# A change to a kernel

A Trainium2 kernel in raw Bass. Each change is traced through the code before it is run; then its result is given, and at the end why.

## The inputs

From the reference program:

~~~python
kernel_name = 'mk_adj_preln_d1_adj_256_27af99'
~~~

The reference program's inputs, by name, type and shape:

~~~text
x: float32 [32, 512, 256]
adj: float32 [32, 512, 512]
L0_gnn_w_se: float32 [3, 256]
L0_gnn_b_se: float32 [3]
L0_gnn_conv1_w: float32 [256, 256, 1]
L0_gnn_bn1_g: float32 [256]
L0_gnn_bn1_b: float32 [256]
L0_gnn_bn1_m: float32 [256]
L0_gnn_bn1_v: float32 [256]
L0_gnn_conv2_w: float32 [256, 256, 17]
L0_gnn_bn2_g: float32 [256]
L0_gnn_bn2_b: float32 [256]
L0_gnn_bn2_m: float32 [256]
L0_gnn_bn2_v: float32 [256]
L0_gnn_w_msg: float32 [256, 256]
L0_gnn_b_msg: float32 [256]
L0_gnn_w_ih: float32 [768, 512]
L0_gnn_b_ih: float32 [768]
L0_gnn_w_hh: float32 [768, 256]
L0_gnn_b_hh: float32 [768]
~~~

## The kernel

This version passes the check below. Parts that the changes do not touch are left out, as marked.

~~~python
from contextlib import ExitStack
import concourse.bass as bass
import numpy as np
from concourse import mybir
DT = mybir.dt
F32, F16, F32R, I32 = DT.float32, DT.float16, DT.float32r, DT.int32
ALU = mybir.AluOpType
ACT = mybir.ActivationFunctionType
AX = mybir.AxisListType
P = 128
B, N, D = 32, 512, 256
KD = D // P
NB = N // P
# ... lines 14 to 16 left out
TAPS, PAD = 17, 8
G = 8
NGROUP = B // G
# ... lines 20 to 22 left out
QB = 4
# ... lines 24 to 26 left out
W_TOP = 14
# ... lines 28 to 31 left out
NLEAF = 27
NALL = NLEAF * NGROUP
FIVE_TAPS = (0, 1, 3, 4)
LEAF_TAPS = [3 if p // 3 in FIVE_TAPS and p % 3 < 2 else 2 for p in range(NLEAF)]
# ... lines 36 to 39 left out
XRING, WRING, KRING = 4, 3, 4
RING_WORDS = [2 * taps * KD * D for taps in (3, 3, 2)]
WT_ROW = RING_WORDS[0]
# ... lines 43 to 63 left out
def carve(room, start, shape, dtype=F32):
    size = int(np.prod(shape)) // (2 if dtype == F16 else 1)
    names = "abcde"[:len(shape)]
    flat = room[:, start:start + size]
    if dtype != F32:
        flat = flat.bitcast(dtype)
# ... lines 70 to 103 left out
def count(index, per, k=0):
    base, off = index
    return base * per + (off * per + k)
def wait(eng, sem, value):
    if isinstance(value, int) and value <= 0:
        return
    eng.wait_ge(sem, value)
# ... lines 111 to 116 left out
def power_scale(eng, link, biggest, power, scale, inverse, top):
    link(eng.tensor_scalar(biggest, biggest, TINY, None, ALU.max))
    link(eng.tensor_scalar(power.bitcast(I32), biggest.bitcast(I32), EXPO, None, ALU.bitwise_and))
    link(eng.reciprocal(scale, power))
    link(eng.tensor_scalar(scale, scale, float(2.0 ** top), None, ALU.mult))
    link(eng.tensor_scalar(inverse, power, float(2.0 ** -top), None, ALU.mult))
# ... lines 123 to 128 left out
    before = sum(c < p for c in COMMON)
# ... lines 130 to 133 left out
def convolution_phase(nc, io, scratch, shared):
    ident, h_scratch, taps_dram = shared["ident"], shared["h_scratch"], shared["taps"]
    by_group = scratch.rearrange("(r g) k p n -> r k p g n", g=G)
    h_by_batch = h_scratch.rearrange("b k p n -> b p k n")
    ctx = ExitStack()
    with ctx:
        sb = lambda name, shape, dt=F32: ctx.enter_context(nc.sbuf_tensor(name, shape, dt))
        sem = lambda name: ctx.enter_context(nc.semaphore(name))
# ... lines 142 to 160 left out
        x_of = lambda j: first_x[j] if j < G else xa[j % 2]
        h32_of = lambda j: first_h32[j % 2] if j < G else h32
        hh_of = lambda j: first_hh[j % XRING] if j < G else hh
        hl_of = lambda j: first_hl[j % XRING] if j < G else hl
# ... lines 165 to 167 left out
        w1h, w1l = (sb(n, [P, KD, D], F16) for n in ("w1h", "w1l"))
        halves = carve_all(yroom[1], TAP_HALVES)
        spare = carve_all(shared["spare"], SPARE)
        even, pair, odd, gbc, last_tap = halves["even"], halves["pair"], spare["odd"], spare["gbc"], spare["last"]
        conv1_scale, conv1_bias, conv2_scale, conv2_bias = (sb(n, [P, KD]) for n in (
            "conv1_scale", "conv1_bias", "conv2_scale", "conv2_bias"))
        bst = sb("bst", [P, NB, 6])
# ... lines 175 to 184 stand in the diff
        pad_ready, bst_ready, mv_ready, ve_ready, rt_ready, ln_step, ln_ready = map(sem, (
            "pad_ready", "bst_ready", "mv_ready", "ve_ready", "rt_ready", "ln_step", "ln_ready"))
        hrow_ready, turn_ready, h32_ready, hh_ready, hl_ready = map(sem, (
            "hrow_ready", "turn_ready", "h32_ready", "hh_ready", "hl_ready"))
        h_stored = [sem(f"h_stored{i}") for i in range(2)]
        c1_ready, y1_ready, diff_ready, ch_ready, cl_ready = map(sem, (
            "c1_ready", "y1_ready", "diff_ready", "ch_ready", "cl_ready"))
        prod_ready, vector_took, scalar_took, mixed, low_mixed, fin_ready = map(sem, (
            "prod_ready", "vector_took", "scalar_took", "mixed", "low_mixed", "fin_ready"))
        tap_summed, tap_high, tap_rest = map(sem, ("tap_summed", "tap_high", "tap_rest"))
        tap_out = [sem(f"tap_out{i}") for i in range(WRING)]
        tap_in = [sem(f"tap_in{i}") for i in range(WRING)]
        stored = shared["stored"]
        def sp_load(sp, j):
            if j >= G:
                sp.wait_ge(turn_ready, KD * (j - 1))
                sp.sem_inc(loading, 1)
            sp.dma_start(x_of(j)[:, :, :], io["x"][batch_of(j), :, :].rearrange("(j p) d -> p j d", p=P))\
                .then_inc(first_x_in[j] if j < G else x_in[j % 2], 16)
        def x_arrived(eng, j):
            if j < G:
                eng.wait_ge(first_x_in[j], 16)
            else:
                eng.wait_ge(x_in[j % 2], 16 * ((j - G) // 2 + 1))
        def dve_stats(dve, j):
            x_arrived(dve, j)
            for i in range(NB):
                nc.vector.bn_stats(bst[:, i, :], x_of(j)[:, i, :]).then_inc(bst_ready, 1)
# ... lines 213 to 217 left out
            nc.vector.tensor_scalar(ve[:, :], mv[:, :, 1], EPS, H_SCALE ** -2, ALU.add, ALU.mult).then_inc(ve_ready, 1)
        def act_root(act, j):
            act.wait_ge(ve_ready, j + 1)
            nc.scalar.activation(rt[:, :], ve[:, :], ACT.Sqrt).then_inc(rt_ready, 1)
        LN_STEPS = 4
        def dve_norm(dve, j):
            dve.wait_ge(rt_ready, j + 1)
            wait(dve, hrow_ready, NB * (j - 1))
            k = [0]
            def step(ins):
                k[0] += 1
                ins.then_inc(ln_step, 1)
# ... lines 230 to 234 left out
            step(nc.vector.scalar_tensor_tensor(out=ln[j % 2][:, 0, :], in0=nt[:, :], scalar=1.5, in1=r0[:, :],
                                                op0=ALU.add, op1=ALU.mult))
            nc.vector.scalar_tensor_tensor(out=ln[j % 2][:, 1, :], in0=mv[:, :, 0], scalar=-1.0,
                                           in1=ln[j % 2][:, 0, :], op0=ALU.mult, op1=ALU.mult).then_inc(ln_ready, 1)
        def act_rows(act, j):
            act.wait_ge(ln_ready, j + 1)
            for i in range(NB):
# ... lines 242 to 260 stand in the diff
                nc.scalar.activation(to[:, c, :], turn[c][:, :, :].rearrange("p j r -> p (j r)"), ACT.Copy)\
# ... lines 262 to 268 stand in the diff
            eng.wait_ge(h_stored[1], 16 * (G // 2))
        def dve_split(dve, j):
            dve.wait_ge(hh_ready, j + 1)
            nc.vector.tensor_tensor(hl_of(j)[:, :, :], h32_of(j)[:, :, :], hh_of(j)[:, :, :], ALU.subtract).then_inc(hl_ready, 1)
        def pe_conv1(pe, j):
            pe.wait_ge(hl_ready, j + 1)
            for ob in range(KD):
                wait(pe, y1_ready, KD * (j - 1) + ob + 1)
                pairs = [(w, h, k) for k in range(KD) for w, h in ((w1h, hh_of(j)), (w1h, hl_of(j)), (w1l, hh_of(j)))]
                for i, (w, h, k) in enumerate(pairs):
                    last = nc.tensor.matmul(c1p[ob][:, :, :].rearrange("p r c -> p (r c)"),
                                            w[:, k, ob * P:(ob + 1) * P], h[:, k, :],
                                            start=(i == 0), stop=(i == len(pairs) - 1))
                last.then_inc(c1_ready, 1)
        def act_y_out(act, j):
# ... lines 284 to 286 left out
            for ob in range(KD):
                act.wait_ge(c1_ready, KD * j + ob + 1)
# ... lines 289 to 292 left out
        def pool_pads(pool, g, of):
# ... lines 294 to 296 left out
            for w in (0, EW - 1):
                last = nc.gpsimd.memset(ys[g % 2][:, of, :, :, w * QB:(w + 1) * QB], 0.0)
            last.then_inc(pad_ready, 1)
# ... lines 300 to 307 left out
        def act_high(act, leaf):
            g, p = divmod(leaf, NLEAF)
            wait(act, prod_ready, 2 * (leaf - XRING + 1))
            if p == 0:
                act.wait_ge(y1_ready, KD * G * (g + 1))
            else:
                act.wait_ge(diff_ready, ND * g + DIFF0[p + 1])
            nc.scalar.activation(chs[:, leaf % XRING, :, leaf_span(p)], source(leaf), ACT.Copy).then_inc(ch_ready, 1)
# ... lines 316 to 320 left out
        def differences(dve, leaf):
            g, p = divmod(leaf, NLEAF)
            y = yrows[g % 2]
            w, h, f = slice(0, KW), slice(0, KW - QB), slice(QB, KW)
            d = ND * g + DIFF0[p]
            halves = lambda c: y[:, :, c::4, :].rearrange("p g e w -> p e g w")
            def difference(out, a, b):
                nonlocal d
                wait(dve, diff_ready, d)
                nc.vector.tensor_tensor(out, a, b, ALU.subtract).then_inc(diff_ready, 1)
                d += 1
            if p == 1:
                dve.wait_ge(y1_ready, KD * G * (g + 1))
            if p % 3:
                wait(dve, cl_ready, leaf - 2)
                n = leaf_span(p)
                s = halves(3) if p < 3 else (db if p in (10, 11, 19, 20) else mix)[:, :, :, :]
                if p % 3 == 1:
                    difference(third[:, 0, :, n], s[:, 0, :, n], s[:, 1, :, n])
                else:
                    difference(third[:, 1, :, n], s[:, 0, :, f], s[:, 1, :, n])
                return
            reader = {3: 24 - NLEAF, 6: 3, 9: 18 - NLEAF, 12: 6, 15: 12, 18: 9, 21: 15, 24: 21}.get(p)
            if reader is not None:
                wait(dve, cl_ready, NLEAF * g + reader + 1)
            if leaf == 3:
                dve.wait_ge(h_stored[1], 16 * (G // 2))
            if p == 3:
                difference(mix[:, :, :, :], halves(1), halves(3))
            elif p == 6:
                difference(mix[:, 0, :, w], y[:, :, 5, w], y[:, :, 3, w])
                difference(mix[:, 1, :, h], y[:, :, 1, f], y[:, :, 7, h])
            elif p == 9:
                difference(da[:, :, :, :], halves(0), halves(1))
                difference(db[:, :, :, :], halves(2), halves(3))
            elif p == 12:
                difference(mix[:, :, :, :], da[:, :, :, :], db[:, :, :, :])
            elif p in (15, 24):
                difference(mix[:, 0, :, w], da[:, 1, :, w], db[:, 0, :, w])
                difference(mix[:, 1, :, h], da[:, 0, :, f], db[:, 1, :, h])
            elif p == 18:
                difference(da[:, :, :, :], halves(2), halves(1))
                difference(db[:, 0, :, w], y[:, :, 4, w], y[:, :, 3, w])
                difference(db[:, 1, :, h], y[:, :, 0, f], y[:, :, 7, h])
            elif p == 21:
                difference(mix[:, :, :, h], da[:, :, :, h], db[:, :, :, h])
        bank = lambda leaf, ob: kp[(2 * leaf + ob) % KRING][:, :, :].rearrange("p g r -> p (g r)")
        def pe_product(pe, leaf):
            g, p = divmod(leaf, NLEAF)
            taps = LEAF_TAPS[p]
# ... lines 371 to 377 left out
            for ob in range(KD):
# ... lines 379 to 385 left out
                for i, (w, x, t, k) in enumerate(steps):
                    last = nc.tensor.matmul(kp[(2 * leaf + ob) % KRING][:, :, :], w[:, t, k, ob * P:(ob + 1) * P],
# ... lines 388 to 464 left out
        def tap_views(p):
            s, k = divmod(p, 3)
            table, off, by = {0: (gbc, 0, 1), 1: (pair, 0, 2), 2: (pair, 1, 2), 3: (gbc, 0, 1), 4: (even, 0, 2),
# ... lines 468 to 471 left out
        def dve_tap_sum(dve, p):
            firsts, seconds = tap_views(p)
            if p in (9, 18):
                dve.wait_ge(tap_rest, p - 6)
                t = even if p == 9 else odd
                nc.vector.tensor_tensor(gbc[:, :, :], t[:, 0::2, :], t[:, 1::2, :], ALU.add).then_inc(gbc_ready, 1)
            if p // 3 in (0, 3, 6):
                dve.wait_ge(gbc_ready, p // 9 + 1)
            wait(dve, tap_rest, p - 2)
            nc.vector.tensor_tensor(tap_sum[:, :, :], firsts, seconds, ALU.add).then_inc(tap_summed, 1)
# ... lines 482 to 485 left out
        def act_tap_high(act, p):
            act.wait_ge(s["w2_scaled"], 1)
            act.wait_ge(gbc_ready, 1 + (p >= 9) + (p >= 18))
            act.wait_ge(tap_summed, p // 3 + 1)
            wait(act, prod_ready, 2 * (p - WRING + 1))
            if p >= WRING:
                act.wait_ge(tap_out[p % WRING], 16 * (p // WRING))
            wh, _ = weights(p)
            for t, n, view in tap_sources(p):
                last = nc.scalar.activation(wh[:, t:t + n, :, :].rearrange("p t k d -> p t (k d)"), view, ACT.Copy,
                                            scale=w2scale[:, 0:1])
            last.then_inc(tap_high, 1)
        def dve_tap_rest(dve, p):
            dve.wait_ge(tap_high, p + 1)
            wh, wl = weights(p)
            for t, n, view in tap_sources(p):
                h, o = (w[:, t:t + n, :, :].rearrange("p t k d -> p t (k d)") for w in (wh, wl))
                last = nc.vector.scalar_tensor_tensor(out=o, in0=view, scalar=w2scale[:, 0:1], in1=h,
                                                      op0=ALU.mult, op1=ALU.subtract)
            last.then_inc(tap_rest, 1)
# ... lines 506 to 509 left out
        def sp_tap_load(sp, leaf):
# ... lines 511 to 513 left out
            sp.wait_ge(tap_out[p % WRING], 16 * (NLEAF // WRING))
            sp.dma_start(ring_row(leaf % WRING)[:, 0:n], taps_dram[p, :, 0:n]).then_inc(tap_in[leaf % WRING], 16)
        gbc_ready, scales_ready, conv1_ready = sem("gbc_ready"), sem("scales_ready"), sem("conv1_ready")
        tap_squares = carve(work_room, 0, (8 * KD * D,))[0]
        tables = [(even, slice(0, 8)), (odd, slice(8, 16)), (last_tap, slice(16, TAPS))]
        flat_table = lambda t: t[:, :, :].rearrange("p t n -> p (t n)") if t is not last_tap else t[:, :]
        early = ring_row(WRING - 1).bitcast(F32)
        raw1, at = carve(early, 0, (KD, D))
        ones, at = carve(early, at, (P,))
# ... lines 523 to 528 stand in the diff
        veps, root, bn, work = (sb(n, [P, 2, KD]) for n in ("veps2", "root2", "bn2", "work2"))
        ymax, ypow, yscale, yinv, cpow, cb_max, w2sum, w2norm, w2big, w2pow, w2scale, w2inv = (sb(n, [P, 1]) for n in (
            "ymax", "ypow", "yscale", "yinv", "cpow", "cb_max", "w2sum", "w2norm", "w2big", "w2pow", "w2scale", "w2inv"))
# ... lines 532 to 540 stand in the diff
        raw_ih = gw["raw_ih"]
        raws = carve_all(shared["side"], RAW_GATES)
        raw_hh, raw_m, raw_s, wm_all = (raws[n] for n in "raw_hh raw_m raw_s wm_all".split())
# ... lines 544 to 548 left out
        (small_in, big_in, s_cleared, s_in, v_in, g_step, g_scaled, g_turned, g_high, g_rest, wm_ready, wm_out,
         wm_in) = map(sem, ("small_in", "big_in", "s_cleared", "s_in", "v_in", "g_step", "g_scaled",
# ... lines 551 to 567 left out
        def batches(g, p, at):
            return [G * (g + 1) + q for q in range(G) if g + 1 < NGROUP and at(g, q) == p]
        loads_x = lambda g, p: batches(g, p, lambda g, q: max(0, first_turn(g, q) - 3))
        stats = lambda g, p: batches(g, p, lambda g, q: first_turn(g, q) - 1)
        h_outs = lambda g, p: batches(g, p, lambda g, q: first_turn(g, q) + 1)
        y_outs = lambda g, p: batches(g, p, lambda g, q: first_conv1(g, q) + 1)
# ... lines 574 to 595 stand in the diff
                for ob in range(KD):
                    sp.wait_ge(stored[ob], 16 * LAST)
                all_h_stored(sp)
                sp.wait_ge(c1_ready, KD * B)
                sp.dma_start(raw_ih[:, :, :].rearrange("p (g f) i -> p g (f i)", f=KD), pairs(io["w_ih"])).then_inc(big_in, 16)
                sp.dma_start(raw_hh[:, :, :].rearrange("p (g f) i -> p g (f i)", f=KD), pairs(io["w_hh"])).then_inc(small_in, 16)
                sp.dma_start(raw_m[:, :, :], io["w_msg"].rearrange("(o p) i -> p o i", p=P)).then_inc(small_in, 16)
                sp.dma_start(gw["rows"][:, :], io["rows"]).then_inc(small_in, 16)
                sp.wait_ge(s_cleared, 2)
                for r in S_ROWS:
# ... lines 606 to 614 stand in the diff
                if g == LAST and p == 3:
                    gate_loads()
                if g == LAST and p == 15:
                    sp.wait_ge(tap_rest, NLEAF)
                    sp.dma_start(shared["first"]["h_next"][:, :, :], paired(h_scratch, 0)).then_inc(shared["h_in"], 16)
                    load_adjacency(sp, io, 0, shared["first"]["adj0"], shared["adj_in0"])
        @block.gpsimd
        def _(pool):
            bounds = shared["bounds"]
            def message_bound():
                with nc.allow_non_contiguous_dma(reason="a vector is turned into a row"):
                    pool.wait_ge(wm_ready, 1)
# ... lines 627 to 638 stand in the diff
                    pool.wait_ge(tap_rest, p + 1 if p == 8 else 18)
                    pool_pads(pool, 1, slice(1, 2) if p == 8 else slice(0, 1))
                if 0 < g < LAST and p == 5:
                    pool_pads(pool, g + 1, slice(0, HB))
                if g == LAST and p == 4:
                    with nc.allow_non_contiguous_dma(reason="small vectors"):
                        for vector, name in ((vih, "b_ih"), (vhh, "b_hh")):
                            pool.dma_start(vector[:, :].rearrange("p (g f) -> p g f", f=KD),
                                           io[name].rearrange("(g p f) -> p g f", p=P, f=KD)).then_inc(v_in, 16)
                        pool.wait_ge(s_cleared, 2)
                        for r in S_ROWS:
                            pool.dma_start(gw["s_bias"][r:r + 3, :], io["b_se"].rearrange("(p a) -> p a", a=1)).then_inc(v_in, 16)
                if g == LAST and p == 5:
# ... lines 652 to 669 stand in the diff
                act.wait_ge(s[f"raw2_in{i}"], 16)
# ... lines 671 to 695 stand in the diff
                sources, high_part, _ = chunks[u]
                act.wait_ge(g_turned, u + 1)
                nc.scalar.activation(high_part, g_bank[u % 4][:, 0:len(sources), :], ACT.Copy).then_inc(g_high, 1)
            for leaf in range(NALL + 2):
                g, p = divmod(leaf, NLEAF)
                if 0 < leaf <= NALL and (leaf - 1) % NLEAF in COMMON:
# ... lines 702 to 708 stand in the diff
                if leaf >= 2 and (leaf - 2) % NLEAF in FINISHED:
                    act_finish(act, leaf - 2)
                for j in h_outs(g, p):
                    act_h_out(act, j)
                for j in y_outs(g, p):
                    act_y_out(act, j)
                for j in stats(g, p):
                    act_rows(act, j)
                if g == LAST:
# ... lines 718 to 720 left out
                    if p == 25:
                        first = shared["first"]
                        act.wait_ge(shared["h_in"], 16)
                        nc.scalar.activation(first["hh20"][:, :, :], first["h_next"][:, :, :], ACT.Copy)\
                            .then_inc(shared["hh_ready"], 1)
# ... lines 726 to 728 left out
        def _(dve):
            v = nc.vector
            steps = [0, 0]
            def link(ins):
                steps[0] += 1
                ins.then_inc(s["dve_step"], 1)
                dve.wait_ge(s["dve_step"], steps[0])
            def glink(ins):
                steps[1] += 1
# ... lines 738 to 753 stand in the diff
            def tap_norm_diagonal():
                dve.wait_ge(s["w2_rooted"], 1)
                dve.wait_ge(s["id_in"], 16)
                v.tensor_scalar(wdiag[:, :], ident[:, :], w2norm[:, 0:1], None, ALU.mult).then_inc(s["wdiag_ready"], 1)
            def tap_scale():
                dve.wait_ge(s["norm_spread"], 1)
                link(v.tensor_reduce(w2big[:, :], norm_row, AX.X, ALU.max))
                power_scale(v, link, w2big[:, :], w2pow[:, :], w2scale[:, :], w2inv[:, :], W2_TOP)
                v.sem_inc(s["w2_scaled"], 1)
# ... lines 763 to 769 stand in the diff
                    dve.wait_ge(s["w1_high"], u + 1)
                    v.tensor_tensor(w1l[:, :, u * P:(u + 1) * P], wt_bank[u][:, 0:KD, :], w1h[:, :, u * P:(u + 1) * P],
                                    ALU.subtract).then_inc(s["w1_rest"], 1)
            def batch_norm_scales():
# ... lines 774 to 779 left out
                dve.wait_ge(s["norm_ready"], 1)
                link(v.tensor_tensor(bound[:, :], small["norm"][:, :], small["w1inv"][:, :], ALU.mult))
# ... lines 782 to 796 left out
                link(v.tensor_tensor(t1[:, :], bn[:, 0, :], small["w1inv"][:, :], ALU.mult))
                v.tensor_scalar(conv1_scale[:, :], t1[:, :], yscale[:, 0:1], float(2.0 ** -H_TOP),
                                ALU.mult, ALU.mult).then_inc(conv1_ready, 1)
            def output_bound():
                link(v.scalar_tensor_tensor(out=t1[:, :], in0=bn[:, 1, :], scalar=-1.0, in1=bn[:, 1, :],
                                            op0=ALU.mult, op1=ALU.max))
                link(v.tensor_scalar(small["cbound"][:, :], t1[:, :], w2big[:, 0:1], None, ALU.mult))
                link(v.scalar_tensor_tensor(out=t1[:, :], in0=conv2_bias[:, :], scalar=-1.0, in1=conv2_bias[:, :],
                                            op0=ALU.mult, op1=ALU.max))
                cb = small["cbound"][:, :]
                link(v.tensor_scalar(cb, cb, ymax[:, 0:1], 6.0 * P, ALU.mult, ALU.mult))
# ... lines 808 to 813 stand in the diff
                if i + 1 < G:
                    dve_stats(dve, i + 1)
# ... lines 816 to 846 stand in the diff
                link(v.tensor_scalar(conv2_scale[:, :], t1[:, :], yinv[:, 0:1], None, ALU.mult))
                dve.wait_ge(s["cb_in"], 16)
                link(v.tensor_reduce(cb_max[:, :], cb_all[:, :], AX.X, ALU.max))
                power_scale(v, link, cb_max[:, :], cpow[:, :], gw["xc_scale"][:, :], gw["xc_inv"][:, :], W_TOP)
                v.tensor_scalar(gw["xc_h"][:, :], gw["xc_scale"][:, :], 1.0 / H_SCALE, None, ALU.mult)
                v.tensor_scalar(conv2_bias[:, :], conv2_bias[:, :], gw["xc_scale"][:, 0:1], None, ALU.mult)
                v.tensor_scalar(conv2_scale[:, :], conv2_scale[:, :], gw["xc_scale"][:, 0:1], None, ALU.mult)\
                    .then_inc(scales_ready, 1)
            def gate_clear():
                all_h_stored(dve)
                dve.wait_ge(c1_ready, KD * B)
                v.memset(raw_s[:, :], 0.0).then_inc(s_cleared, 1)
                v.memset(gw["s_bias"][:, :], 0.0).then_inc(s_cleared, 1)
            def gate_max():
# ... lines 861 to 863 left out
                v.tensor_reduce(wmax[:, 0:NHH], raw_hh[:, :, :], AX.X, ALU.max, apply_absolute_value=True)
                dve.wait_ge(s_in, 16 * len(S_ROWS))
                glink(v.tensor_reduce(wmax[:, NS - 1:NS], raw_s[:, :], AX.X, ALU.max, apply_absolute_value=True))
            def gate_input_max():
                dve.wait_ge(big_in, 16)
                v.tensor_reduce(cmax[:, :], raw_ih[:, :, 0:D], AX.X, ALU.max, apply_absolute_value=True)
                glink(v.tensor_reduce(nmax[:, :], raw_ih[:, :, D:2 * D], AX.X, ALU.max, apply_absolute_value=True))
# ... lines 871 to 876 stand in the diff
                glink(v.scalar_tensor_tensor(out=spare_row, in0=msg_bias[:, 0, :], scalar=-1.0, in1=msg_bias[:, 0, :],
                                             op0=ALU.mult, op1=ALU.max))
                glink(v.scalar_tensor_tensor(out=spare_row, in0=row, scalar=16.25 * 16, in1=spare_row,
                                             op0=ALU.mult, op1=ALU.add))
                glink(v.tensor_reduce(mb_max[:, :], spare_row, AX.X, ALU.max))
                power_scale(v, glink, mb_max[:, :], mb_pow[:, :], mscale[:, :], minv[:, :], W_TOP)
# ... lines 883 to 906 left out
            def gate_input_scaled(lo, hi):
                for o in range(lo, hi):
                    v.tensor_scalar(raw_ih[:, o, 0:D], raw_ih[:, o, 0:D], cscale[:, o:o + 1], None, ALU.mult)
                    last = v.tensor_scalar(raw_ih[:, o, D:2 * D], raw_ih[:, o, D:2 * D], nscale[:, o:o + 1], None, ALU.mult)
                if hi == NHH:
                    last.then_inc(g_scaled, 1)
# ... lines 913 to 919 left out
            def gate_rests(u):
                sources, high_part, rest_part = chunks[u]
                dve.wait_ge(g_high, u + 1)
                v.tensor_tensor(rest_part, g_bank[u % 4][:, 0:len(sources), :], high_part, ALU.subtract).then_inc(g_rest, 1)
            for leaf in range(NALL + 1):
# ... lines 925 to 929 left out
                if leaf + 4 < NALL:
                    differences(dve, leaf + 4)
                if leaf + 3 < NALL:
# ... lines 933 to 935 left out
                if g == 0:
                    if p == 3:
                        convolution_scales()
# ... lines 939 to 945 stand in the diff
                    dve_split(dve, j)
                if g == LAST:
# ... lines 948 to 964 left out
                    if p == 26:
                        first = shared["first"]
                        dve.wait_ge(shared["hh_ready"], 1)
                        v.tensor_tensor(first["hl20"][:, :, :], first["h_next"][:, :, :], first["hh20"][:, :, :],
                                        ALU.subtract).then_inc(shared["hl_ready"], 1)
        @block.tensor
        def _(pe):
            pe.wait_ge(s["id_in"], 16)
            pe.wait_ge(s["ones_ready"], 1)
            pe.wait_ge(s["w1_scaled"], 1)
            for ob in range(KD):
                for ib in range(KD):
                    last = nc.tensor.transpose(wt_bank[ob][:, ib, :], raw1[:, ob, ib * P:(ib + 1) * P], ident[:, :])
                last.then_inc(s["turned"], 1)
# ... lines 979 to 997 stand in the diff
                    pe.wait_ge(h32_ready, KD * B)
                    pe.wait_ge(y1_ready, KD * B)
                if u >= 4:
                    pe.wait_ge(g_rest, u - 3)
                for j, source_block in enumerate(chunks[u][0]):
                    last = nc.tensor.transpose(g_bank[u % 4][:, j, :], source_block, ident[:, :])
                last.then_inc(g_turned, 1)
            for leaf in range(NALL):
# ... lines 1006 to 1015 left out
def gate_constants(nc, ctx, room):
    sb = lambda name, shape, dt=F32: ctx.enter_context(nc.sbuf_tensor(name, shape, dt))
# ... lines 1018 to 1026 left out
        "msg_bias": sb("msg_bias", [P, 2, D]),
# ... lines 1028 to 1033 left out
def gate_phase(nc, io, scratch, shared, out):
    ident, h_scratch = shared["ident"], shared["h_scratch"]
    ctx = ExitStack()
    with ctx:
        sb = lambda name, shape, dt=F32: ctx.enter_context(nc.sbuf_tensor(name, shape, dt))
        sem = lambda name: ctx.enter_context(nc.semaphore(name))
# ... lines 1040 to 1044 left out
        whh, whl, wih, wil, wmh, wml, wsh, wsl, gate_inv, gate_half, gate_bias, hn_bias, s_inv, s_bias, msg_inv, \
            msg_bias, rows = (g[n] for n in "whh whl wih wil wmh wml wsh wsl gate_inv gate_half gate_bias hn_bias "
# ... lines 1047 to 1051 left out
        turned = [sb(f"turned{i}", [P, N]) for i in two]
# ... lines 1053 to 1072 left out
        px = [ctx.enter_context(nc.psum_tensor(f"px{i}", [P, N], F32)) for i in range(KD)]
        pu = [ctx.enter_context(nc.psum_tensor(f"pu{i}", [P, N], F32)) for i in range(3)]
# ... lines 1075 to 1077 left out
        h_in, hs_ready, hh_ready, hl_ready, stored = (shared[n] for n in "h_in hs_ready hh_ready hl_ready stored".split())
# ... lines 1079 to 1094 left out
        def index(b):
            return b[0] + b[1]
# ... lines 1097 to 1125 left out
        def _(sp):
# ... lines 1127 to 1173 left out
        def _(pool):
# ... lines 1175 to 1197 left out
        def _(act):
# ... lines 1199 to 1301 left out
        def _(dve):
# ... lines 1303 to 1429 left out
        def _(pe):
# ... lines 1431 to 1433 left out
            def gate(b, k):
# ... lines 1435 to 1452 left out
                for j, (w, t) in enumerate(steps):
# ... lines 1454 to 1459 left out
                    last = mm(bank, w, t, start=(j == 0), stop=(j == len(steps) - 1))
# ... lines 1461 to 1467 left out
            def distance_rows_mm(n):
# ... lines 1469 to 1472 left out
                for j, (w, t) in enumerate(steps):
                    last = mm(pu[0][:, :], w, t, start=(j == 0), stop=(j == len(steps) - 1))
                last.then_inc(s_ready, 1)
            def messages(n):
                i = par(n)
                for m in range(NB):
                    steps = [(of_block(h[i][:, c, :], m), w[:, c, :]) for c in range(KD)
                             for h, w in ((hh, wmh), (hh, wml), (hl, wmh))]
                    for j, (h, w) in enumerate(steps):
                        last = mm(pu[1 + m // 2][:, (m % 2) * D:(m % 2 + 1) * D], h, w,
# ... lines 1483 to 1493 left out
            def aggregate(n, m):
# ... lines 1495 to 1498 left out
                for c in range(KD):
                    cols = slice(c * P, (c + 1) * P)
                    for j, (w, t) in enumerate(((mh, ah), (mh, al), (ml, ah))):
                        last = mm(px[c][:, :], w[:, m, cols], t[m % 2][:, :],
# ... lines 1503 to 1540 left out
_NAMES = {
# ... lines 1542 to 1547 left out
def build(nc, io, out):
    scratch = nc.dram_tensor("conv_scratch", (B, KD, P, N), F32, kind="Internal").ap()
    with ExitStack() as ctx:
        shared = {
            "ident": ctx.enter_context(nc.sbuf_tensor("ident", [P, P], F32)),
            "h_scratch": nc.dram_tensor("h_scratch", (B, KD, P, N), F32, kind="Internal").ap(),
            "bounds": nc.dram_tensor("bounds", (2, KD * P), F32, kind="Internal").ap(),
            "taps": nc.dram_tensor("tap_scratch", (NLEAF, P, WT_ROW), F16, kind="Internal").ap(),
        }
        rooms = [("y_room0", Y_WORDS), ("y_room1", Y_WORDS), ("side", words(SIDE)), ("spare", words(SPARE))]
        for name, size in rooms:
            shared[name] = ctx.enter_context(nc.sbuf_tensor(name, [P, size], F32))
        shared["gates"] = gate_constants(nc, ctx, shared["y_room0"])
        shared["first"] = carve_all(shared["spare"], FIRST)
        for name in ("h_in", "adj_in0", "hs_ready", "hh_ready", "hl_ready"):
            shared[name] = ctx.enter_context(nc.semaphore("gate_" + name))
        shared["stored"] = [ctx.enter_context(nc.semaphore(f"stored{i}")) for i in range(KD)]
        convolution_phase(nc, io, scratch, shared)
        gate_phase(nc, io, scratch, shared, out)
def kernel(**inputs):
    import concourse.bacc as bacc
    from concourse.bass_utils import run_bass_kernel_spmd
    nc = bacc.Bacc("TRN2", target_bir_lowering=False, num_devices=1, dynamic_dma_scratch_size=4096)
    arrays = {f"in_{short}": np.ascontiguousarray(inputs[name]) for name, short in _NAMES.items()}
# ... lines 1572 to 1577 stand in the diff
          for name, a in arrays.items()}
    out = nc.dram_tensor("out_y", (B, N, D), F32, kind="ExternalOutput").ap()
    build(nc, io, out)
    result = run_bass_kernel_spmd(nc, [arrays], core_ids=[0])
    return result.results[0]["out_y"]
~~~

## The check

Each version is built for the chip and then run in the instruction-level simulator with its race detector on. The run must end, and the outputs must be finite and agree with the reference within bounds. A version can fail by a data race, a semaphore race, a deadlock, NaN or inf, wrong values, a read of memory that it has not written, or a refusal by the build. The simulator fills memory that was never written with NaN and refuses most reads of bytes that still belong to an earlier tile.

## Change 1, to the kernel above

~~~diff
--- before.py
+++ after.py
@@ -175,10 +175,13 @@
         mv = sb("mv", [P, NB, 2])
         ve, rt, r0, nt = (sb(n, [P, NB]) for n in ("ve", "rt", "r0", "nt"))
         ln = [sb(f"ln{i}", [P, 2, NB]) for i in range(2)]
-        turn = [ctx.enter_context(nc.psum_tensor(f"turn{i}", [P, NB, P], F32)) for i in range(KD)]
+        turn_pair = ctx.enter_context(nc.psum_tensor("turn_pair", [P, KD, NB, P], F32))
+        turn = [turn_pair[:, c, :, :] for c in range(KD)]
         c1p = [ctx.enter_context(nc.psum_tensor(f"c1p{i}", [P, E, PHASES], F32)) for i in range(KD)]
         kpair = [ctx.enter_context(nc.psum_tensor(f"kpair{i}", [P, KD, HB, E * QB], F32)) for i in range(KRING // KD)]
         kp = [kpair[i // KD][:, i % KD, :, :] for i in range(KRING)]
+        spare_turn = kpair[1][:, :, :, :].rearrange("p o g r -> p o (g r)").rearrange("p o (j r) -> p o j r", r=P)
+        turn_of = lambda j: spare_turn if j < G and j % 2 else turn_pair[:, :, :, :]
         x_in = [sem(f"x_in{i}") for i in range(2)]
         first_x_in = [sem(f"first_x_in{i}") for i in range(G)]
         loading, aggregating = sem("loading"), sem("aggregating")
@@ -242,19 +245,43 @@
                 nc.scalar.activation(x_of(j)[:, i, :], x_of(j)[:, i, :], ACT.Relu,
                                      bias=ln[j % 2][:, 1, i:i + 1], scale=ln[j % 2][:, 0, i:i + 1])\
                     .then_inc(hrow_ready, 1)
+        def pool_rows(pool, j):
+            pool.wait_ge(ln_ready, j + 1)
+            for i in range(NB):
+                nc.gpsimd.tensor_scalar(x_of(j)[:, i, :], x_of(j)[:, i, :], ln[j % 2][:, 0, i:i + 1], ln[j % 2][:, 1, i:i + 1],
+                                        ALU.mult, ALU.add).then_inc(hrow_ready, 1)
         def pe_turn(pe, j):
             pe.wait_ge(hrow_ready, NB * (j + 1))
+            if j < G:
+                wait(pe, h32_ready, KD * (j - 1))
+                wait(pe, hl_ready, j - 1)
             for c in range(KD):
-                wait(pe, h32_ready, KD * (j - 1) + c + 1)
+                if j >= G:
+                    wait(pe, h32_ready, KD * (j - 1) + c + 1)
                 for i in range(NB):
-                    last = nc.tensor.transpose(turn[c][:, i, :], x_of(j)[:, i, c * P:(c + 1) * P], ident[:, :])
+                    last = nc.tensor.transpose(turn_of(j)[:, c, i, :], x_of(j)[:, i, c * P:(c + 1) * P], ident[:, :])
                 last.then_inc(turn_ready, 1)
         def stores_of(j):
             return (0, G // 2 + j - G) if j >= G else (j % 2, j // 2)
+        def act_first_h_out(act, j):
+            flat = turn_of(j).rearrange("p k j r -> p k (j r)")
+            act.wait_ge(turn_ready, KD * (j + 1))
+            wait(act, c1_ready, KD * (j - XRING + 1))
+            nc.scalar.activation(hh_of(j)[:, :, :], flat, ACT.Relu).then_inc(hh_ready, 1)
+            wait(act, h_stored[j % 2], 16 * (j // 2))
+            nc.scalar.activation(h32_of(j)[:, :, :], flat, ACT.Relu).then_inc(h32_ready, KD)
+        def sp_first_h_store(sp, j):
+            sp.wait_ge(h32_ready, KD * (j + 1))
+            sp.dma_start(h_by_batch[j, :, :, :], h32_of(j)[:, :, :]).then_inc(h_stored[j % 2], 16)
+        def dve_first_split(dve, j):
+            dve.wait_ge(hh_ready, j + 1)
+            nc.vector.scalar_tensor_tensor(out=hl_of(j)[:, :, :], in0=turn_of(j).rearrange("p k j r -> p k (j r)"),
+                                           scalar=0.0, in1=hh_of(j)[:, :, :], op0=ALU.max, op1=ALU.subtract)\
+                .then_inc(hl_ready, 1)
         def act_h_out(act, j):
             to = h32_of(j)
             buffer, earlier = stores_of(j)
-            wait(act, hl_ready, j if j >= G else j - 1)
+            act.wait_ge(hl_ready, j)
             wait(act, h_stored[buffer], 16 * earlier)
             for c in range(KD):
                 act.wait_ge(turn_ready, KD * j + c + 1)
@@ -262,7 +289,7 @@
                     .then_inc(h32_ready, 1)
             act.wait_ge(h32_ready, KD * (j + 1))
             act.dma_start(h_by_batch[batch_of(j), :, :, :], to[:, :, :]).then_inc(h_stored[buffer], 16)
-            wait(act, c1_ready, KD * j if j > G else KD * (j - XRING + 1) if j < G else 0)
+            wait(act, c1_ready, KD * j if j > G else 0)
             nc.scalar.activation(hh_of(j)[:, :, :], to[:, :, :], ACT.Copy).then_inc(hh_ready, 1)
         def all_h_stored(eng):
             eng.wait_ge(h_stored[0], 16 * (G // 2 + B - G))
@@ -523,6 +550,7 @@
         wdiag, at = carve(early, at, (P,))
         diag = [tap_sum[:, 0, ob * P:(ob + 1) * P] for ob in range(KD)]
         sq_junk = sb("sq_junk", [P, D])
+        first_root = sb("first_root", [P, 1])
         vec = sb("vec", [P, 8, KD])
         names = "work1 norm2 norm w1max w1pow w1scale w1inv bound cbound"
         small = {n: sb(n, [P, KD]) for n in names.split()}
@@ -532,9 +560,9 @@
         w2squares = sb("w2squares", [P, 3])
         wt_bank = [k[:, :, :].rearrange("p g r -> p (g r)").rearrange("p (j c) -> p j c", c=P) for k in kp]
         bound_row = c1p[1][:, :, :].rearrange("p r c -> p (r c)").rearrange("p (k c) -> p k c", c=P)[:, 0:KD, :]
-        norm_row = wt_bank[KD][:, 0, :]
+        norm_row = wt_bank[0][:, 0, :]
         cb_all = sq_junk
-        s = {n: sem(n) for n in ("cbound_ready cb_out cb_in ones_ready vec_in raw1_in raw2_in0 raw2_in1 raw2_in2 id_in dve_step "
+        s = {n: sem(n) for n in ("cbound_ready cb_out cb_in ones_ready vec_in mb_in raw1_in raw2_in0 raw2_in1 raw2_in2 id_in dve_step "
                                  "act_step veps_ready root_ready w1_scaled norm_ready diag_ready row_ready "
                                  "turned w1_high w1_rest pairs_ready squared w2_summed w2_rooted wdiag_ready norm_spread w2_scaled").split()}
         gw = shared["gates"]
@@ -574,22 +602,32 @@
         block = ctx.enter_context(nc.Block())
         @block.sync
         def _(sp):
-            sp.dma_start(ident[:, :], io["ident"]).then_inc(s["id_in"], 16)
-            sp.dma_start(raw1[:, :, :], io["conv1_w"].rearrange("(ob p) i k -> p ob (i k)", p=P)).then_inc(s["raw1_in"], 16)
-            sp_load(sp, 0)
-            sp_load(sp, 1)
-            for i, (table, taps) in enumerate(tables):
+            def tap_table_load(i):
+                table, taps = tables[i]
                 sp.dma_start(flat_table(table), io["conv2_w"][:, taps, :].rearrange("p t n -> p (t n)"))\
                     .then_inc(s[f"raw2_in{i}"], 16)
-                for j in ((2, 3), (4, 5), (6, 7))[i]:
-                    sp_load(sp, j)
+            sp_load(sp, 0)
+            sp.dma_start(raw1[:, :, :], io["conv1_w"].rearrange("(ob p) i k -> p ob (i k)", p=P)).then_inc(s["raw1_in"], 16)
+            sp.dma_start(ident[:, :], io["ident"]).then_inc(s["id_in"], 16)
+            sp_load(sp, 1)
+            sp.dma_start(vec[:, :, :], io["norms"]).then_inc(s["vec_in"], 16)
+            sp_load(sp, 2)
+            tap_table_load(0)
+            for j in range(3, 6):
+                sp_load(sp, j)
+            tap_table_load(1)
+            sp_load(sp, 6)
+            tap_table_load(2)
+            sp_load(sp, 7)
+            for j in range(G):
+                sp_first_h_store(sp, j)
             bounds = shared["bounds"]
             with nc.allow_non_contiguous_dma(reason="a vector is turned into a row"):
                 sp.wait_ge(s["cbound_ready"], 1)
                 sp.dma_start(bounds[0, :].rearrange("(k p) -> p k", p=P), small["cbound"][:, :]).then_inc(s["cb_out"], 16)
                 sp.wait_ge(s["cb_out"], 16)
                 sp.dma_start(cb_all[:, :], bounds[0, :].partition_broadcast(P)).then_inc(s["cb_in"], 16)
-            for p in range(2):
+            for p in range(3):
                 sp_tap_store(sp, p)
             def gate_loads():
                 pairs = lambda w: w.rearrange("(g p f) i -> p g (f i)", p=P, f=KD)
@@ -606,9 +644,9 @@
                     sp.dma_start(raw_s[r:r + 3, :], io["w_se"]).then_inc(s_in, 16)
             for leaf in range(NALL):
                 g, p = divmod(leaf, NLEAF)
-                if leaf + 2 < NLEAF:
+                if 2 < leaf + 2 < NLEAF:
                     sp_tap_store(sp, leaf + 2)
-                elif leaf + 2 < NALL:
+                elif NLEAF <= leaf + 2 < NALL:
                     sp_tap_load(sp, leaf + 2)
                 for j in loads_x(g, p):
                     sp_load(sp, j)
@@ -627,12 +665,11 @@
                     pool.dma_start(bounds[1, :].rearrange("(k p) -> p k", p=P), wmax[:, NHH:NHH + KD]).then_inc(wm_out, 16)
                     pool.wait_ge(wm_out, 16)
                     pool.dma_start(wm_all[:, :], bounds[1, :].partition_broadcast(P)).then_inc(wm_in, 16)
-            with nc.allow_non_contiguous_dma(reason="256-element vectors"):
-                for j, n in enumerate(("bn1_g", "bn1_b", "bn1_m", "bn1_v", "bn2_g", "bn2_b", "bn2_m", "bn2_v")):
-                    pool.dma_start(vec[:, j, :], io[n].rearrange("(k p) -> p k", p=P)).then_inc(s["vec_in"], 16)
-                for c in range(2):
-                    pool.dma_start(gw["msg_bias"][:, c, :], io["b_msg"].partition_broadcast(P)).then_inc(s["vec_in"], 16)
             pool_pads(pool, 0, slice(0, HB))
+            for j in range(G):
+                pool_rows(pool, j)
+            for c in range(2):
+                pool.dma_start(gw["msg_bias"][:, c, :], io["b_msg"].partition_broadcast(P)).then_inc(s["mb_in"], 16)
             for leaf in range(NALL):
                 g, p = divmod(leaf, NLEAF)
                 if g == 0 and p in (8, 16):
@@ -652,18 +689,21 @@
                     message_bound()
         @block.scalar
         def _(act):
-            act.wait_ge(s["raw1_in"], 16)
-            act.wait_ge(s["w1_scaled"], 1)
-            for ob in range(KD):
-                if ob:
-                    act.wait_ge(s["act_step"], ob)
-                nc.scalar.activation(sq_junk[:, :], raw1[:, ob, :], ACT.Square,
-                                     accum_out=small["norm2"][:, ob:ob + 1]).then_inc(s["act_step"], 1)
-            act.wait_ge(s["act_step"], KD)
-            nc.scalar.activation(small["norm"][:, :], small["norm2"][:, :], ACT.Sqrt).then_inc(s["norm_ready"], 1)
-            for u in range(KD):
-                act.wait_ge(s["turned"], u + 1)
-                nc.scalar.activation(w1h[:, :, u * P:(u + 1) * P], wt_bank[u][:, 0:KD, :], ACT.Copy).then_inc(s["w1_high"], 1)
+            act.wait_ge(s["ones_ready"], 1)
+            nc.scalar.activation(first_root[:, :], ones[:, 0:1], ACT.Sqrt)
+            def first_layer_norm():
+                act.wait_ge(s["raw1_in"], 16)
+                act.wait_ge(s["w1_scaled"], 1)
+                for ob in range(KD):
+                    if ob:
+                        act.wait_ge(s["act_step"], ob)
+                    nc.scalar.activation(sq_junk[:, :], raw1[:, ob, :], ACT.Square,
+                                         accum_out=small["norm2"][:, ob:ob + 1]).then_inc(s["act_step"], 1)
+                act.wait_ge(s["act_step"], KD)
+                nc.scalar.activation(small["norm"][:, :], small["norm2"][:, :], ACT.Sqrt).then_inc(s["norm_ready"], 1)
+                for u in range(KD):
+                    act.wait_ge(s["turned"], u + 1)
+                    nc.scalar.activation(w1h[:, :, u * P:(u + 1) * P], wt_bank[u][:, 0:KD, :], ACT.Copy).then_inc(s["w1_high"], 1)
             def tap_norm(i):
                 table = tables[i][0]
                 n = 8 * KD * D if i < 2 else KD * D
@@ -671,25 +711,27 @@
                 wait(act, s["squared"], i)
                 nc.scalar.activation(tap_squares[:, 0:n], flat_table(table), ACT.Square,
                                      accum_out=w2squares[:, i:i + 1]).then_inc(s["squared"], 1)
+            NORM_AT = (4, 6, 7)
             for i in range(G + 4):
                 if i < G:
                     act_root(act, i)
+                if i == 0:
+                    first_layer_norm()
                 if 2 <= i < G + 2:
-                    act_h_out(act, i - 2)
+                    act_first_h_out(act, i - 2)
                 if i == 1:
                     act.wait_ge(s["veps_ready"], 1)
                     nc.scalar.activation(root[:, :, :], veps[:, :, :], ACT.Sqrt).then_inc(s["root_ready"], 1)
-                if 2 <= i < 5:
-                    tap_norm(i - 2)
-                if i == 5:
+                if i in NORM_AT:
+                    tap_norm(NORM_AT.index(i))
+                if i == G:
                     act.wait_ge(s["w2_summed"], 1)
                     nc.scalar.activation(w2norm[:, :], w2sum[:, :], ACT.Sqrt).then_inc(s["w2_rooted"], 1)
                 if i >= 4:
                     act_y_out(act, i - 4)
-                if i < G:
-                    act_rows(act, i)
-                if G <= i < G + 2:
-                    act_tap_high(act, i - G)
+                if i == G + 2:
+                    for p in range(3):
+                        act_tap_high(act, p)
             for leaf in range(3):
                 act_high(act, leaf)
             def gate_highs(u):
@@ -702,7 +744,7 @@
                     act_keep(act, leaf - 1)
                 if leaf + 3 < NALL:
                     act_high(act, leaf + 3)
-                if leaf + 2 < NLEAF:
+                if 2 < leaf + 2 < NLEAF:
                     act_tap_high(act, leaf + 2)
                 for j in stats(g, p):
                     act_root(act, j)
@@ -738,16 +780,17 @@
                 ins.then_inc(g_step, 1)
                 dve.wait_ge(g_step, steps[1])
             v.memset(ones[:, :], 1.0).then_inc(s["ones_ready"], 1)
-            dve.wait_ge(s["raw1_in"], 16)
-            link(v.tensor_reduce(small["w1max"][:, :], raw1[:, :, :], AX.X, ALU.max, apply_absolute_value=True))
-            power_scale(v, link, small["w1max"][:, :], small["w1pow"][:, :], small["w1scale"][:, :],
-                        small["w1inv"][:, :], W_TOP)
-            for ob in range(KD):
-                ins = v.tensor_scalar(raw1[:, ob, :], raw1[:, ob, :], small["w1scale"][:, ob:ob + 1], None, ALU.mult)
-                if ob < KD - 1:
-                    link(ins)
-                else:
-                    ins.then_inc(s["w1_scaled"], 1)
+            def first_layer_powers():
+                dve.wait_ge(s["raw1_in"], 16)
+                link(v.tensor_reduce(small["w1max"][:, :], raw1[:, :, :], AX.X, ALU.max, apply_absolute_value=True))
+                power_scale(v, link, small["w1max"][:, :], small["w1pow"][:, :], small["w1scale"][:, :],
+                            small["w1inv"][:, :], W_TOP)
+                for ob in range(KD):
+                    ins = v.tensor_scalar(raw1[:, ob, :], raw1[:, ob, :], small["w1scale"][:, ob:ob + 1], None, ALU.mult)
+                    if ob < KD - 1:
+                        link(ins)
+                    else:
+                        ins.then_inc(s["w1_scaled"], 1)
             def tap_sum_of_squares():
                 dve.wait_ge(s["squared"], 3)
                 v.tensor_reduce(w2sum[:, :], w2squares[:, :], AX.X, ALU.add).then_inc(s["w2_summed"], 1)
@@ -763,7 +806,7 @@
             vt = vec[:, :, :].rearrange("p (a c) k -> p a c k", a=2)
             bound, t1 = small["bound"], small["work1"]
             def batch_norm_roots():
-                dve.wait_ge(s["vec_in"], 10 * 16)
+                dve.wait_ge(s["vec_in"], 16)
                 link(v.tensor_scalar(veps[:, :, :], vt[:, :, 3, :], EPS, None, ALU.add))
                 v.tensor_copy(work[:, :, :], veps[:, :, :]).then_inc(s["veps_ready"], 1)
                 for u in range(KD):
@@ -808,6 +851,7 @@
                 link(v.tensor_tensor(cb, cb, t1[:, :], ALU.add))
                 v.tensor_scalar(cb, cb, 16.25, None, ALU.add).then_inc(s["cbound_ready"], 1)
             dve_stats(dve, 0)
+            first_layer_powers()
             for i in range(G + 2):
                 if i < G:
                     dve_norm(dve, i)
@@ -816,31 +860,31 @@
                 if i == 0:
                     batch_norm_roots()
                 if i == 1:
+                    dve.wait_ge(s["id_in"], 16)
                     batch_norm_scales()
-                    dve.wait_ge(s["id_in"], 16)
+                if i == G:
+                    tap_sum_of_squares()
                 if i >= 2:
-                    dve_split(dve, i - 2)
+                    dve_first_split(dve, i - 2)
                 if i == 2:
                     first_layer_scales()
-                if i == 4:
-                    for k in range(3):
+                if i == 6:
+                    for k in range(2):
                         dve.wait_ge(s[f"raw2_in{k}"], 16)
                     v.tensor_tensor(pair[:, :, :], even[:, :, :], odd[:, :, :], ALU.add).then_inc(s["pairs_ready"], 1)
-                    tap_sum_of_squares()
-                if i == 5:
-                    tap_norm_diagonal()
+                if i == 7:
                     dve.wait_ge(s["pairs_ready"], 1)
                     v.tensor_tensor(gbc[:, :, :], pair[:, 0::2, :], pair[:, 1::2, :], ALU.add).then_inc(gbc_ready, 1)
-                if i == 6:
+                if i == G:
+                    tap_norm_diagonal()
+                    dve_tap_sum(dve, 0)
+                if i == G + 1:
                     tap_scale()
-                    dve_tap_sum(dve, 0)
-                if i == 7:
                     output_bound()
-            dve_tap_rest(dve, 0)
-            dve_tap_rest(dve, 1)
-            for leaf in range(1, 4):
-                differences(dve, leaf)
+            for p in range(3):
+                dve_tap_rest(dve, p)
             for leaf in range(3):
+                differences(dve, leaf + 1)
                 dve_rest(dve, leaf)
             def convolution_scales():
                 link(v.tensor_scalar(t1[:, :], bn[:, 1, :], w2inv[:, 0:1], None, ALU.mult))
@@ -871,6 +915,7 @@
             def gate_scales():
                 msg_inv, msg_bias = gw["msg_inv"], gw["msg_bias"]
                 dve.wait_ge(wm_in, 16)
+                dve.wait_ge(s["mb_in"], 2 * 16)
                 dve.wait_ge(wm_ready, 1)
                 row, spare_row = msg_inv[:, 0, :], msg_inv[:, 1, :]
                 glink(v.tensor_scalar(row, wm_all[:, :], TINY, None, ALU.max))
@@ -939,7 +984,8 @@
                     if p + 2 < NLEAF:
                         if (p + 3) % 3 == 0 and p + 3 < NLEAF:
                             dve_tap_sum(dve, p + 3)
-                        dve_tap_rest(dve, p + 2)
+                        if p:
+                            dve_tap_rest(dve, p + 2)
                 for j in stats(g, p):
                     dve_norm(dve, j)
                 for j in h_outs(g, p):
@@ -979,19 +1025,19 @@
             for i in range(1, G + 3):
                 if i <= G:
                     pe_turn(pe, i - 1)
-                if i == 1:
+                if i == 2:
                     for ob in range(KD):
                         pe.wait_ge(s["diag_ready"], ob + 1)
                         nc.tensor.matmul(bound_row[:, ob, :], ones[:, :], diag[ob], start=True, stop=True)\
                             .then_inc(s["row_ready"], 1)
-                if i == 7:
-                    pe.wait_ge(s["wdiag_ready"], 1)
-                    nc.tensor.matmul(norm_row, ones[:, :], wdiag[:, :], start=True, stop=True).then_inc(s["norm_spread"], 1)
                 if i == 3:
                     pe.wait_ge(conv1_ready, 1)
                     pe.wait_ge(s["w1_rest"], KD)
                 if i >= 3:
                     pe_conv1(pe, i - 3)
+                if i == G + 1:
+                    pe.wait_ge(s["wdiag_ready"], 1)
+                    nc.tensor.matmul(norm_row, ones[:, :], wdiag[:, :], start=True, stop=True).then_inc(s["norm_spread"], 1)
             def gate_turns(u):
                 pe.wait_ge(g_scaled, 1 if u < NHH + KD else 2)
                 if u == 0:
@@ -1572,6 +1618,8 @@
     order = [*range(0, TAPS - 1, 2), *range(1, TAPS - 1, 2), TAPS - 1]
     by_input = arrays["in_conv2_w"].reshape(D, KD, P, TAPS).transpose(2, 3, 1, 0)
     arrays["in_conv2_w"] = np.ascontiguousarray(by_input[:, order, :, :]).reshape(P, TAPS, KD * D)
+    norms = [arrays.pop(f"in_bn{layer}_{part}") for layer in (1, 2) for part in "gbmv"]
+    arrays["in_norms"] = np.ascontiguousarray(np.stack(norms).reshape(8, KD, P).transpose(2, 0, 1))
     arrays["in_ident"] = np.eye(P, dtype=np.float32)
     arrays["in_rows"] = distance_rows()
     io = {name[3:]: nc.dram_tensor(name, a.shape, mybir.dt.from_np(a.dtype), kind="ExternalInput").ap()
~~~

### Trace

1. The hunks in order.
 - PSUM: `turn` becomes one `turn_pair`, and `spare_turn` views `kpair[1]` (kp[2], kp[3]).
 - New `pool_rows`, `act_first_h_out`, `sp_first_h_store`, `dve_first_split`; `pe_turn` alternates its banks.
 - `act_h_out` now serves only j >= G.
 - `first_root` and semaphore `mb_in` are added; `norm_row` moves to `wt_bank[0]`.
 - SP reorders its loads, loads `norms`, stores first-group h and makes three tap stores. Later stores start at leaf 1.
 - Pool drops the vector loads, runs rows 0..7, then loads `msg_bias`.
 - ACT: `first_layer_norm` follows root 0, tap norms move to i=4,6,7, and taps 0..2 run at i=10.
 - DVE: `first_layer_powers`, tap sums and scales move, and differences interleave with rests.
 - PE: the bound matmul moves to i=2 and the norm matmul to i=9.
 - Host: eight vectors are packed into `in_norms`.

2. PSUM space. `turn_pair` is KD*NB*P*4 = 4096 bytes, `c1p` takes two banks and the two `kpair` take four. That is 8 banks, as before. Each transpose writes 128 columns inside one bank, so the one-bank limit for a matmul holds. SBUF grows by one [P,1] tile.

3. Do the packed norms match `vec`? The stack order is layer 1 g,b,m,v, then layer 2. `reshape(8, KD, P).transpose(2, 0, 1)` gives [p,j,k] = vector j at k*P+p, equal to the removed "(k p) -> p k". One DMA gives 16 and `wait_ge(s["vec_in"], 16)` asks for 16. The two bias loads give 32 on `mb_in`, and `gate_scales` waits `2 * 16`. Their rows are contiguous in the last dim, so leaving the non-contiguous block changes no run.

4. `pool_rows(j)` rewrites x in place. `ln_ready >= j+1` follows DVE's wait on x and its statistics. GpSimd gets SBUF operands only, with [P,1] fp32 scalars, and each core works on its own partitions. DVE reuses `ln[j%2]` after `hrow_ready >= NB*(j-1)`: for j=2 that is 4, so rows 0 are done. Relu is missing here, but both PSUM readers apply it (`ACT.Relu`, `op0=ALU.max` with 0).

5. `hrow_ready` now has two incrementing engines. Can ACT's rows 8 meet PE's wait of 32 for turn 7? ACT reaches `act_rows(8)` only after `act_first_h_out(7)`, which waits `turn_ready` 16, and that needs PE to have passed 32 already. No mixture is possible.

6. Turn banks. j=0 uses turn_pair and j=1 the spare. j=2 waits `h32_ready` 2 and `hl_ready` 1, so both readers of j=0 are done. j=7 waits 12 and 6, covering j=5. j=8 uses turn_pair; `h32_ready` reaches 16, and PE has passed conv1(7) with `hl_ready` 8, so DVE's read of j=6 is over.

7. hh ring of 4: j=4 waits `c1_ready` 2, so conv1(0) is done, and it had itself waited for split 0. h32: j=2 waits `h_stored[0]` 16, j=7 waits `h_stored[1]` 48. SP stores j after `h32_ready` 2(j+1), which `.then_inc(h32_ready, KD)` supplies. The Trainium skill says compute semaphores increment by 1. Is a step of 2 refused? It gives that as a key constraint without a refusal message, and no printed engine instruction uses another value. This remains a small build risk.

8. ACT and DVE on one bank. After `hh_ready`, DVE's `dve_first_split` reads `turn_of(j)` while ACT's second activation reads the same two banks into h32. Only `h_stored` gates ACT, and for j=0 not even that. Nothing orders the two reads. The Trainium skill's PSUM page counts reads against reads of one bank and quadrant as a collision on silicon. In terms of bytes neither access writes, so a detector of conflicting accesses has no pair here; a bank-level detector would flag j=0. The printed code does not decide which kind is used.

9. Startup waits. DVE: stats 0, powers on raw1, then norm 0 waits rt 1, which ACT gives before `first_layer_norm`. That block needs `w1_scaled` (already given) and `turned` from PE. DVE i=0 needs `w1_high`, given in ACT i=0. ACT i=1 needs `veps_ready` from DVE i=0. DVE i=2 needs `hh_ready` 1 (ACT i=2) and `row_ready` (PE i=2 after turn 1, rows 1, ln 2 from DVE i=1). PE i=3 then needs `conv1_ready`. No cycle.

10. Middle and end. ACT i=7 gives `squared` 3; DVE i=8 sums, splits 6, then waits `w2_rooted`. ACT i=8 passes h_out(6) first, then roots. PE i=9 runs conv1(6), which needs y1 up to 12 from ACT i=9, then norm_row. DVE i=9 waits `norm_spread` after split 7, and ACT i=10 waits `w2_scaled`. SP's eight h stores precede the bound DMA, and nothing they need waits on that DMA. It closes.

11. norm_row in kp[0]: PE waited `w1_rest` KD at i=3, so the old readers are finished. DVE reduces it before `w2_scaled`, hence before `tap_high`, `cl_ready` and product 0's operands exist. The exact product waits are left out. The spare's last readers (j=7) also come before ACT's tap highs and DVE's rests.

12. Ring row 2 holds raw1, ones and wdiag, and `act_tap_high(2)` now writes it at i=10. It waits `w2_scaled`, after `norm_spread`, PE's last use of ones and wdiag. diag in `tap_sum`: `row_ready` was waited at i=2, and `dve_tap_sum(0)` comes at i=8. Tap 2 appears once on each engine: DVE `if p:`, ACT and SP `2 < leaf + 2`. At leaf 25 SP's elif holds with 27, so the first ring load remains.

13. The pair sum waits for tables 0 and 1; table 2 is waited by tap_norm. `tap_squares` finishes before differences, because DVE waited `squared` 3. What else overlaps work_room is left out. The interleave: rest(1) needs high(1), which needs difference 1, issued earlier; difference 3 waits `h_stored[1]` 64, which SP supplies.

14. Weighing. Values, counts and waits agree throughout. The riskiest new access is the shared PSUM read of `turn_of(j)` by ACT and DVE. Its write side is closed by `wait(pe, hl_ready, j - 1)` together with the `h32_ready` wait, while the read pair stays open for a bank-level check. The KD increment is second. The forecast is a pass, with a bank conflict as the main alternative.

Verdict before the run: it passes the check (chance of passing: 62 in 100).

### Result

The version failed with a data race.

~~~text
PsumBankConflict: PSUM bank conflict (core 0): DVE READ(turn_pair) and the earlier Activation READ(turn_pair) both use PSUM bank 0, partitions 0-31, and nothing orders them: the earlier instruction is Activation instruction #12 and engine DVE is only synchronized with Activation instructions through #11.
Prior Instruction I-577 : ACT Activation out=[dt.float32@side_set+2048:[[4096, 128], [1, 1024]]] in=[dt.float32@turn_pair_set:[[1024, 128], [1, 1024]], 0, 1, 0] func=ActivationFunctionType.Relu  update:S[h32_ready]+=2
Current Instruction I-2052 : DVE TensorScalarPtr wait:S[hh_ready]>=1 out=[dt.float16@cls_set:[[4224, 128], [1, 1024]]] in=[dt.float32@turn_pair_set:[[1024, 128], [1, 1024]], 0, dt.float16@chs_set:[[4224, 128], [1, 1024]]] op0=AluOpType.max reverse0=False op1=AluOpType.subtract reverse1=False apply_transpose=False is_tensor_scalar_addr=False is_scalar_tensor_tensor=True is_tensor_tensor_scan=False negate_second_output=False  update:S[hl_ready]++1
  Fil
~~~

## Trying a fix

Step 8 found this: Activation #12, I-577, is the h32 read of `turn_pair`; I-2052 waits only `hh_ready` 1, covering #11. Both read bank 0. DVE's split needs `h32_ready` at `KD * (j + 1)`, leaving both ACT reads adjacent. The message is cut after "Fil".

~~~diff
--- before.py
+++ after.py
@@ -276,4 +276,5 @@
         def dve_first_split(dve, j):
             dve.wait_ge(hh_ready, j + 1)
+            dve.wait_ge(h32_ready, KD * (j + 1))
             nc.vector.scalar_tensor_tensor(out=hl_of(j)[:, :, :], in0=turn_of(j).rearrange("p k j r -> p k (j r)"),
                                            scalar=0.0, in1=hh_of(j)[:, :, :], op0=ALU.max, op1=ALU.subtract)\
~~~

For each first-group j, `h32_ready` reaches KD*(j+1) only after both ACT reads, so DVE reads the banks alone; PE's next write still waits for both readers. ACT's h32 write needs only the store of j-2, which SP issues without DVE, so no wait cycle appears. The count is 2 for j=0 and 16 for j=7. A fault in omitted overlays or later stages may have been hidden, since the run stopped early. Chance of passing: 77 in 100.

The patched version passed the check.

The run confirms the wait, though not on a chip. The wait removes the overlap of DVE's split with the h32 activation, which read the same banks; that overlap was the fault. An alternative that was not run is ACT waiting for `hl_ready` at j+1 before that activation. "needs only the store of j-2" is false: ACT also waits for `turn_ready`, which from j = 2 rests on DVE's split of j-2 through `wait(pe, hl_ready, j - 1)`, and from j = 4 for `c1_ready`, which rests on DVE's split of j-4. These are splits of earlier batches, which DVE issues before the split of j. There is still no wait cycle.

## Why change 1 failed

The deciding rule is in the Trainium skill's PSUM page: two engines may not use one bank and quadrant at once, reads against reads included. The earlier kernel's h path was protected because there `act_h_out` alone read `turn`; hh and the split came from the SBUF copy `h32_of(j)`.

A chip can meet this fault. The page measured ScalarE-read with VectorE-read raising `PSUM_COLLISION` and returning wrong data. This kernel on a chip was not run.

The trace in hindsight. Step 8 found the pair but left the finding open with "The printed code does not decide which kind is used", on the thought that the detector might compare only bytes. The PSUM page that it cited counts reads against reads. The check names only "a data race" and does not say whether its detector works by bank, so the trace could not prove the report, but a known breach of the rule should have made failure the forecast. Step 14 ranked a certain missing order as a mere alternative to a pass, and its "Values, counts and waits agree throughout" is false, since the wait between these two reads was missing.

Step 7 held `.then_inc(h32_ready, KD)` as a build risk. The message shows that increment built and in use, and the patched version keeps it, so it was no fault under this check; the chip was not run. Recounting the other waits tried, for instance 12 and 6 for j = 7 in step 6 and 64 in step 13, gives the same numbers.

To carry over. When a change lets two different engines access one PSUM bank and quadrant, find what orders each pair of accesses, even where both only read and even where their bytes are disjoint. A wait on the first of two activations does not cover the second.
